# A change to a kernel

A Trainium2 kernel in raw Bass. Each change is traced through the code before it is run; then its result is given, and at the end why.

## The inputs

From the reference program:

~~~python
kernel_name = 'mk_recurrent_d1_jaxref_r4_9e49bf'
~~~

The reference program's inputs, by name, type and shape:

~~~text
L0_attn_hidden_states: float32 [4, 512, 512]
L0_attn_slope_rate: float32 [16, 1, 1]
L0_attn_w_qkv: float32 [6144, 512]
L0_attn_w_gate: float32 [2048, 512]
L0_attn_w_out: float32 [512, 2048]
L0_attn_norm_w: float32 [2048]
L0_ffn_router_weight: float32 [64, 512]
L0_ffn_router_bias: float32 [64]
L0_ffn_expert_bias: float32 [64, 512]
~~~

## The kernel

This version passes the check below. Parts that the changes do not touch are left out, as marked.

~~~python
from contextlib import ExitStack
import concourse.bass as bass
from concourse import mybir
from concourse.alu_op_type import AluOpType as ALU
F32 = mybir.dt.float32
F32R = mybir.dt.float32r
ACT = mybir.ActivationFunctionType
AX = mybir.AxisListType
P = 128
NBATCH, SEQ, HID = 4, 512, 512
NHEAD, HD = 16, 128
CH = 128
NCH = SEQ // CH
KC = HID // P
PAIRS = NHEAD // 2
NEXP, TOPK = 64, 8
VR = 2 * HD + NEXP
LN_EPS, RMS_EPS = 1e-5, 1e-6
FILLS = 8
LAST_FILLS = 10
LAST = PAIRS - 1
def lightning_block(nc: bass.Bass, x, wqk, wv, wg, wo, slope, norm_w, router_w, router_b, expert_b,
# ... lines 23 to 25 left out
    with ExitStack() as ctx:
        def sb(name, shape, dt=F32):
            return ctx.enter_context(nc.sbuf_tensor(name, shape, dt))
        def sem(name):
            return ctx.enter_context(nc.semaphore(name))
# ... lines 31 to 36 left out
        wv_hi = sb("wv_hi", [P, KC, VR], F32R)
        wv_lo = sb("wv_lo", [P, KC, VR], F32R)
# ... lines 39 to 44 left out
        q_t = sb("q_t", [P, 2, SEQ])
# ... lines 46 to 65 left out
        NEG_SLOPE, KEY_DECAY, BLOCK_DECAY = range(3)
# ... lines 67 to 71 left out
        expert_hi = sb("expert_hi", [2 * NEXP, HID], F32R)
        expert_lo = sb("expert_lo", [2 * NEXP, HID], F32R)
# ... lines 74 to 83 left out
        router_row = gated[:, 0, 0:KC * NEXP].rearrange("p (k e) -> p k e", k=KC)
        expert_row = gated[:, 1, :]
        res_row = land_v[:, :].rearrange("p (c h) -> p c h", c=2)
        def bank(name):
            return ctx.enter_context(nc.psum_tensor(name, [P, 512], F32))
# ... lines 89 to 92 left out
        head_ps = bank("head_ps")
        out_ps = [bank("out_ps0"), bank("out_ps1")]
        last_head_ps = proj_ps[0]
        def xt_bank(b, k):
            return (out_ps + [score_ps, kv_ps])[k] if b == 0 else out_ps[k % 2]
# ... lines 98 to 100 left out
        ffn_const_in = sem("ffn_const_in")
        first_h, first_l = sem("first_h"), sem("first_l")
        ffn_const_h, ffn_const_l = sem("ffn_const_h"), sem("ffn_const_l")
# ... lines 104 to 120 left out
        proj_done, proj_taken = sem("proj_done"), sem("proj_taken")
        turn_done, k_row_set = sem("turn_done"), sem("k_row_set")
        score_done, probs_set = sem("score_done"), sem("probs_set")
        q_decayed = sem("q_decayed")
        kv_done, state_set = sem("kv_done"), sem("state_set")
        head_done, gated_set = sem("head_done"), sem("gated_set")
# ... lines 127 to 132 left out
        bias_done, ffn_sum, ffn_silu = sem("bias_done"), sem("ffn_sum"), sem("ffn_silu")
        rms_done, rms_root, rms_step = sem("rms_done"), sem("rms_root"), sem("rms_step")
        scaled, summed, stored = sem("scaled"), sem("summed"), sem("stored")
        FFN_STEPS = 10
        LN_STEPS = NCH + 5
        RMS_STEPS = 5
        def fills_before(step, last):
            return FILLS * step + (LAST_FILLS - FILLS) * (step - NBATCH * LAST if last else 0)
        block = ctx.enter_context(nc.Block())
        @block.sync
        def _(sp):
            for c in range(NCH):
                sp.dma_start(acc[:, 0, c, :], x_t[0][:, c, :]).then_inc(x0_in[c], 16)
            sp.dma_start(land_a[:, :], wqk[0]).then_inc(wqk_in, 16)
            sp.dma_start(tab[:, :, :], tables).then_inc(const_in, 16)
            sp.dma_start(cols[:, :], columns).then_inc(const_in, 16)
            sp.dma_start(slopes[:, :], slope).then_inc(const_in, 16)
            sp.dma_start(norms[:, :], norm_w).then_inc(const_in, 16)
            sp.dma_start(land_v[:, :], wv[0]).then_inc(wv_in, 16)
            for b in range(1, NBATCH):
                sp.dma_start(acc[:, b, :, :], x_t[b]).then_inc(x_in[b], 16)
            sp.dma_start(router_row, router_w).then_inc(ffn_const_in, 16)
            sp.dma_start(router_bias[:, :], router_b).then_inc(ffn_const_in, 16)
            for half in range(2):
                sp.dma_start(expert_row[half * NEXP:(half + 1) * NEXP, :], expert_b).then_inc(ffn_const_in, 16)
            def load_gate_out(pair):
                sp.wait_ge(wqk_l, pair + 1)
                sp.dma_start(land_a[:, 0:1024], wg[pair]).then_inc(wg_in, 16)
                sp.dma_start(land_a[:, 1024:2048], wo[pair]).then_inc(wo_in, 16)
            load_gate_out(0)
            with sp.Fori(1, PAIRS) as pair:
                sp.wait_ge(wv_l, pair)
                sp.dma_start(land_v[:, :], wv[pair]).then_inc(wv_in, 16)
                sp.wait_ge(wg_l, pair)
                sp.wait_ge(wo_l, pair)
                sp.dma_start(land_a[:, :], wqk[pair]).then_inc(wqk_in, 16)
                load_gate_out(pair)
            def load_res(b, c):
                n = b * NCH + c
                if n >= NBATCH * NCH - 2:
                    sp.wait_ge(score_done, 2 * NBATCH * PAIRS)
                    dst = k_t[:, n % 2, :]
                else:
                    dst = res_row[:, n % 2, :]
                    if n >= 2:
                        sp.wait_ge(summed, n - 1)
                    else:
                        sp.wait_ge(wv_l, PAIRS)
                sp.dma_start(dst, x_t[b][:, c, :]).then_inc(res_in[n % 2], 16)
            sp.wait_ge(wg_l, PAIRS)
            sp.wait_ge(wo_l, PAIRS)
            sp.dma_start(ffn_row, x_t[0]).then_inc(ffn_in, 16)
            load_res(0, 0)
            load_res(0, 1)
            for b in range(NBATCH):
                for c in range(NCH):
                    n = b * NCH + c
                    sp.wait_ge(summed, n + 1)
                    sp.dma_start(out_t[b][:, c, :], acc[:, b, c, :]).then_inc(stored, 16)
                    if n + 2 < NBATCH * NCH - 2:
                        load_res((n + 2) // NCH, (n + 2) % NCH)
                if b + 1 < NBATCH:
                    sp.dma_start(ffn_row, x_t[b + 1]).then_inc(ffn_in, 16)
                if b == NBATCH - 2:
                    load_res(NBATCH - 1, 2)
                    load_res(NBATCH - 1, 3)
            sp.wait_ge(stored, 16 * NBATCH * NCH)
        @block.tensor
        def _(pe):
            def product(dst, w_hi, w_lo, m_hi, m_lo, first, last):
                pe.matmul(dst, w_hi, m_hi, start=first, stop=False)
                pe.matmul(dst, w_hi, m_lo, start=False, stop=False)
                return pe.matmul(dst, w_lo, m_hi, start=False, stop=last)
            def turn_rows(b, chunks):
                for k in chunks:
                    n = KC * b + k
                    if b >= 2 and k == 0:
                        pe.wait_ge(acc_set, NCH * (b - 1))
                    if n >= KC:
                        pe.wait_ge(xt_l, max(n - 1, KC))
                    for c in range(NCH):
                        if k == 0:
                            pe.wait_ge(ln_row, NCH * b + c + 1)
                        last = pe.transpose(xt_bank(b, k)[:, c * P:(c + 1) * P],
                                            acc[:, b, c, k * P:(k + 1) * P], ident)
                    last.then_inc(xt_turned, 1)
            def free_bank(base, fill, first):
                if not (first and fill < 2):
                    pe.wait_ge(proj_taken, base + fill - 1)
                return proj_ps[fill % 2]
            def project(base, b, fill, w_hi, w_lo, first, by_chunk=False):
                ps = free_bank(base, fill, first)
                for k in range(KC):
                    if by_chunk:
                        pe.wait_ge(xt_l, KC * b + k + 1)
                    cols_b = slice(b * SEQ, (b + 1) * SEQ)
                    last = product(ps[:, :], w_hi[:, k, :], w_lo[:, k, :], xt_hi[:, k, cols_b],
                                   xt_lo[:, k, cols_b], k == 0, k == KC - 1)
                last.then_inc(proj_done, 1)
            def project_v(base, b, half):
                ps = free_bank(base, 4 + half, False)
                for i in range(2):
                    tok = b * SEQ + (2 * half + i) * P
                    for k in range(KC):
                        last = product(ps[:, i * 256:(i + 1) * 256], xt_hi[:, k, tok:tok + P],
                                       xt_lo[:, k, tok:tok + P], wv_hi[:, k, 0:2 * HD],
                                       wv_lo[:, k, 0:2 * HD], k == 0, k == KC - 1)
                last.then_inc(proj_done, 1)
            def project_v_logits(base, b, tile):
                ps = free_bank(base, 4 + tile, False)
                tok = b * SEQ + tile * P
                for k in range(KC):
                    last = product(ps[:, 0:VR], xt_hi[:, k, tok:tok + P], xt_lo[:, k, tok:tok + P],
                                   wv_hi[:, k, :], wv_lo[:, k, :], k == 0, k == KC - 1)
                last.then_inc(proj_done, 1)
            def turn_and_score(step, base, h, first):
                pe.wait_ge(proj_taken, base + 2 * h + 2)
                if not (first and h == 0):
                    pe.wait_ge(k_row_set, 2 * step + h)
# ... lines 252 to 259 left out
                last.then_inc(score_done, 1)
            def kv_products(step, v_taken, h, first):
                pe.wait_ge(k_row_set, 2 * step + h + 1)
                pe.wait_ge(proj_taken, v_taken)
                if not (first and h == 0):
                    pe.wait_ge(state_set, (NCH - 1) * (2 * step + h))
                for c in range(NCH - 1):
                    last = pe.matmul(kv_ps[:, c * HD:(c + 1) * HD], k_row[:, h, c, :],
                                     v_row[:, c, h * HD:(h + 1) * HD], start=True, stop=True)
                last.then_inc(kv_done, 1)
            def head_output(step, h, first, ps=head_ps):
                pe.wait_ge(probs_set, 2 * step + h + 1)
                pe.wait_ge(q_decayed, 2 * step + h + 1)
                pe.wait_ge(state_set, (NCH - 1) * (2 * step + h + 1))
                if not (first and h == 0) and ps is head_ps:
                    pe.wait_ge(square_set, 2 * step + h)
                for c in range(NCH):
                    at = slice(c * CH, (c + 1) * CH)
                    last = pe.matmul(ps[:, at], v_row[:, c, h * HD:(h + 1) * HD], probs[:, h, c, :],
                                     start=True, stop=c == 0)
                    if c:
                        last = pe.matmul(ps[:, at], state[:, c - 1, :], q_t[:, h, at],
                                         start=False, stop=True)
                last.then_inc(head_done, 1)
            def output_projection(step, pair_after, first):
                pe.wait_ge(gate_l, 2 * step + 2)
                pe.wait_ge(wo_l, pair_after)
                for c in range(NCH):
                    if not (first and c < 2):
                        pe.wait_ge(acc_set, NCH * step + c - 1)
                    at = slice(c * P, (c + 1) * P)
                    for h in range(2):
                        last = product(out_ps[c % 2][:, :], gate_hi[:, h, at], gate_lo[:, h, at],
                                       wo_hi[:, h, :], wo_lo[:, h, :], h == 0, h == 1)
                    last.then_inc(out_done, 1)
            def turn_top(b):
                pe.wait_ge(ffn_step, FFN_STEPS * (b + 1))
                for c in range(NCH):
                    last = pe.transpose(turn_ps[:, c * P:(c + 1) * P],
                                        top_parts[:, c, :, :].rearrange("p s e -> p (s e)").bitcast(F32), ident)
                last.then_inc(top_turned, 1)
            def bias_products(b):
                pe.wait_ge(top_set, b + 1)
                for c in range(NCH):
                    if c >= 2:
                        pe.wait_ge(ffn_sum, NCH * b + c - 1)
                    else:
                        pe.wait_ge(acc_set, NCH * (NBATCH * LAST + b))
                    pe.matmul(out_ps[c % 2][:, :], top_t[:, c, :], expert_hi[:, :], start=True, stop=False)
                    pe.matmul(out_ps[c % 2][:, :], top_t[:, c, :], expert_lo[:, :], start=False,
                              stop=True).then_inc(bias_done, 1)
            def sum_squares(b):
                pe.wait_ge(square_used, 2 * (NBATCH * LAST + b + 1))
                pe.wait_ge(top_set, b + 1)
                for c in range(NCH):
                    tok = b * SEQ + c * P
                    last = pe.matmul(turn_ps[:, c:c + 1], acc_sq[:, tok:tok + P], cols[:, 1:2],
                                     start=True, stop=True)
                last.then_inc(rms_done, 1)
            def step_of(pair, b, peel_first=False, peel_last=False):
                step = NBATCH * pair + b
                first = peel_first and b == 0
                base = fills_before(step, peel_last)
                gate = (LAST_FILLS if peel_last else FILLS) - 2
                if b == 0 and not first:
                    pe.wait_ge(wqk_l, pair + 1)
                if first:
                    pe.wait_ge(first_l, 1)
                project(base, b, 0, wqk_hi[:, 0], wqk_lo[:, 0], first, by_chunk=peel_first)
                if not first:
                    head_output(step - 1, 1, False)
                if first:
                    pe.wait_ge(wqk_l, 1)
                project(base, b, 1, wqk_hi[:, 1], wqk_lo[:, 1], first)
                project(base, b, 2, wqk_hi[:, 2], wqk_lo[:, 2], first)
                if peel_last and b:
                    sum_squares(b - 1)
                if not first:
                    if peel_last and b:
                        pe.wait_ge(ffn_sum, NCH * b)
                    output_projection(step - 1, pair if b == 0 else pair + 1, first=peel_first and b == 1)
                if peel_last and b:
                    pe.wait_ge(rms_root, b)
                turn_and_score(step, base, 0, first)
                project(base, b, 3, wqk_hi[:, 3], wqk_lo[:, 3], first)
                if b == 0:
                    pe.wait_ge(wv_l, pair + 1)
                if peel_last:
                    if b == 0:
                        pe.wait_ge(ffn_const_l, 2)
                    project_v_logits(base, b, 0)
                    project_v_logits(base, b, 1)
                    turn_and_score(step, base, 1, first)
                    project_v_logits(base, b, 2)
                    project_v_logits(base, b, 3)
                else:
                    project_v(base, b, 0)
                    turn_and_score(step, base, 1, first)
                    project_v(base, b, 1)
                if b == 0:
                    pe.wait_ge(wg_l, pair + 1)
                project(base, b, gate, wg_hi[:, 0], wg_lo[:, 0], first)
                turn_next = peel_first and b + 1 < NBATCH
                if turn_next:
                    turn_rows(b + 1, (0, 1))
                kv_products(step, base + gate, 0, first)
                project(base, b, gate + 1, wg_hi[:, 1], wg_lo[:, 1], first)
                if turn_next:
                    turn_rows(b + 1, (2, 3))
                if peel_last:
                    turn_top(b)
                kv_products(step, base + gate, 1, first)
                head_output(step, 0, first)
                if peel_last:
                    bias_products(b)
            pe.wait_ge(const_in, 64)
            turn_rows(0, range(KC))
            for b in range(NBATCH):
                step_of(0, b, peel_first=True)
            with pe.Fori(1, LAST) as pair:
                for b in range(NBATCH):
                    step_of(pair, b)
            for b in range(NBATCH):
                step_of(LAST, b, peel_last=True)
            head_output(NBATCH * PAIRS - 1, 1, False, ps=last_head_ps)
            sum_squares(NBATCH - 1)
            output_projection(NBATCH * PAIRS - 1, PAIRS, first=False)
        @block.scalar
        def _(act):
            def decays(pair):
                act.wait_ge(cols_set, pair + 1)
                for h in range(2):
                    head = pair_cols[:, h, NEG_SLOPE:NEG_SLOPE + 1]
                    act.activation(decay[:, h, 0, :], lag, ACT.Exp, scale=head)
                    last = act.activation(decay[:, h, 1, :], query_pos, ACT.Exp, scale=head)
                last.then_inc(decay_exp, 1)
            def split_hi(src, hi, arrived, done, pair):
                act.wait_ge(arrived, 16 * (pair + 1))
                act.activation(hi, src, ACT.Copy).then_inc(done, 1)
            def first_part(lo, hi):
                act.wait_ge(wqk_in, 16)
                return act.activation(wqk_hi[:, lo:hi, :, :].rearrange("p a k o -> p (a k o)"),
                                      land_a[:, lo * KC * HD:hi * KC * HD], ACT.Copy)
            def wqk_part(pair):
                split_hi(land_a[:, :], wqk_hi[:, :, :, :].rearrange("p a k o -> p (a k o)"), wqk_in, wqk_h, pair)
            def wv_part(pair):
                split_hi(land_v[:, :].rearrange("p (k o) -> p k o", k=KC), wv_hi[:, :, 0:2 * HD], wv_in, wv_h, pair)
            def wg_part(pair):
                split_hi(land_a[:, 0:1024], wg_hi[:, :, :, :].rearrange("p a k o -> p (a k o)"), wg_in, wg_h, pair)
            def wo_part(pair):
                split_hi(land_a[:, 1024:2048], wo_hi[:, :, :].rearrange("p a f -> p (a f)"), wo_in, wo_h, pair)
            def root_std(b):
                act.wait_ge(ln_stat, LN_STEPS * b + NCH)
                act.activation(newton[:, 0, :], mean_var[:, NCH * b:NCH * (b + 1), 1], ACT.Sqrt,
                               bias=eps[:, 0:1]).then_inc(ln_std, 1)
            def xt_hi_part(b, chunks):
                for k in chunks:
                    n = KC * b + k
                    act.wait_ge(xt_turned, n + 1)
                    act.activation(xt_hi[:, k, b * SEQ:(b + 1) * SEQ], xt_bank(b, k)[:, :],
                                   ACT.Copy).then_inc(xt_h, 1)
            def take(base, fill, dst, func, scale=1.0):
                act.wait_ge(proj_done, base + fill + 1)
                act.activation(dst, proj_ps[fill % 2][:, :], func, scale=scale).then_inc(proj_taken, 1)
            def take_v_logits(base, b, tile):
                act.wait_ge(proj_done, base + 4 + tile + 1)
                ps = proj_ps[tile % 2]
                if b:
                    act.wait_ge(ffn_step, FFN_STEPS * b)
                act.activation(score[:, tile, :], ps[:, 2 * HD:VR], ACT.Copy).then_inc(logit_taken, 1)
                act.activation(v_row[:, tile, :], ps[:, 0:2 * HD], ACT.Silu).then_inc(proj_taken, 1)
            def take_k_rows(pair, step, h, first):
                act.wait_ge(turn_done, 2 * step + h + 1)
                if not first:
                    act.wait_ge(kv_done, 2 * step + h - 1)
                act.activation(k_row[:, h, :, :].rearrange("p c d -> p (c d)"), turn_ps[:, 0:(NCH - 1) * HD],
                               ACT.Copy, scale=pair_cols[:, h, KEY_DECAY:KEY_DECAY + 1]).then_inc(k_row_set, 1)
            def gated_hi(step, h, pair, first, ps=head_ps):
                act.wait_ge(gated_set, 2 * step + h + 1)
                if not (first and h == 0):
                    act.wait_ge(square_used, 2 * step + h)
                act.activation(square[:, :], ps[:, :], ACT.Square).then_inc(square_set, 1)
                if not first:
                    act.wait_ge(out_done, NCH * step)
                act.wait_ge(norm_set, pair + 1)
                act.activation(gate_hi[:, h, :], gated[:, h, :], ACT.Copy,
                               scale=pair_norm[:, h:h + 1]).then_inc(gate_h, 1)
            def exp_scores(b):
                act.wait_ge(ffn_step, FFN_STEPS * b + 3)
                act.activation(score[:, :, :], score[:, :, :], ACT.Exp).then_inc(score_exp, 1)
            def silu_ffn(b):
                for c in range(NCH):
                    act.wait_ge(ffn_sum, NCH * b + c + 1)
                    act.activation(ffn_row[:, c, :], ffn_row[:, c, :], ACT.Silu).then_inc(ffn_silu, 1)
            def root_rms(b):
                act.wait_ge(rms_done, b + 1)
                if b:
                    act.wait_ge(rms_step, RMS_STEPS * b)
                act.activation(rms[:, :], turn_ps[:, 0:NCH], ACT.Sqrt, bias=eps[:, 1:2],
                               scale=1.0 / (NHEAD * HD))
                act.activation(rms_base[:, :], turn_ps[:, 0:NCH], ACT.Identity, bias=eps[:, 1:2],
                               scale=1.0 / (NHEAD * HD)).then_inc(rms_root, 1)
            def step_of(pair, b, peel_first=False, peel_last=False):
                step = NBATCH * pair + b
                first = peel_first and b == 0
                last_first = peel_first and b == 1
                base = fills_before(step, peel_last)
                gate = (LAST_FILLS if peel_last else FILLS) - 2
                for h in range(2):
                    if not first:
                        act.wait_ge(head_done, 2 * step + h - 1)
                    take(base, 2 * h, q_t[:, h, :], ACT.Silu)
                    if h == 0 and not first:
                        gated_hi(step - 1, 1, pair if b else pair - 1, last_first)
                    if h == 1:
                        if peel_last and b:
                            root_rms(b - 1)
                        if b == 0 and not first:
                            act.wait_ge(proj_done, FILLS * step)
                            wg_part(pair)
                        take_k_rows(pair, step, 0, first)
                    if not first:
                        act.wait_ge(score_done, 2 * step + h - 1)
                    take(base, 2 * h + 1, k_t[:, h, :], ACT.Silu)
                if peel_first and b + 1 < NBATCH:
                    root_std(b + 1)
                if b == 0 and not first:
                    act.wait_ge(out_done, NCH * step)
                    wo_part(pair)
                if not first:
                    act.wait_ge(head_done, 2 * step)
                if peel_last:
                    take_v_logits(base, b, 0)
                    take_v_logits(base, b, 1)
# ... lines 494 to 496 left out
                    exp_scores(b)
                else:
                    take(base, 4, v_row[:, 0:2, :].rearrange("p c d -> p (c d)"), ACT.Silu)
                    take_k_rows(pair, step, 1, first)
                    take(base, 5, v_row[:, 2:4, :].rearrange("p c d -> p (c d)"), ACT.Silu)
                if b == NBATCH - 1 and not peel_last:
                    act.wait_ge(proj_done, FILLS * step + 6)
                    wqk_part(pair + 1)
                    wv_part(pair + 1)
                if first:
                    act.wait_ge(ffn_const_l, 2)
                else:
                    act.wait_ge(gate_l, 2 * step - 1)
                take(base, gate, gated[:, 0, :], ACT.Tanh, 0.5)
                if peel_first and b + 1 < NBATCH:
                    xt_hi_part(b + 1, (0, 1))
                if not first:
                    act.wait_ge(gate_l, 2 * step)
                take(base, gate + 1, gated[:, 1, :], ACT.Tanh, 0.5)
                if peel_first and b + 1 < NBATCH:
                    xt_hi_part(b + 1, (2, 3))
                gated_hi(step, 0, pair, first)
                if peel_last:
                    silu_ffn(b)
                if b == NBATCH - 1 and not peel_last:
                    act.wait_ge(probs_set, 2 * step + 2)
                    act.wait_ge(q_decayed, 2 * step + 2)
                    decays(pair + 1)
            act.wait_ge(eps_set, 2)
            act.preload_act_table(ACT.Sqrt)
            root_std(0)
            first_part(0, 1).then_inc(first_h, 1)
            first_part(1, 4).then_inc(wqk_h, 1)
            xt_hi_part(0, range(KC))
            act.wait_ge(setup_v, 2)
            act.activation(key_decay, key_decay, ACT.Exp).then_inc(setup_a, 1)
            act.activation(block_decay, neg_slope, ACT.Exp, scale=float(CH)).then_inc(setup_a, 1)
            decays(0)
            wv_part(0)
            act.wait_ge(ffn_const_in, 64)
            act.activation(wv_hi[:, :, 2 * HD:VR], router_row, ACT.Copy).then_inc(ffn_const_h, 1)
            act.activation(expert_hi[:, :], expert_row, ACT.Copy).then_inc(ffn_const_h, 1)
            wg_part(0)
            wo_part(0)
            for b in range(NBATCH):
                step_of(0, b, peel_first=True)
            with act.Fori(1, LAST) as pair:
                for b in range(NBATCH):
                    step_of(pair, b)
            for b in range(NBATCH):
                step_of(LAST, b, peel_last=True)
            gated_hi(NBATCH * PAIRS - 1, 1, LAST, False, ps=last_head_ps)
            root_rms(NBATCH - 1)
        @block.gpsimd
        def _(pool):
            pool.memset(eps[:, 0:1], LN_EPS).then_inc(eps_set, 1)
            pool.memset(eps[:, 1:2], RMS_EPS).then_inc(eps_set, 1)
            pool.memset(acc_sq[:, :], 0.0).then_inc(sq_zeroed, 1)
            pool.wait_ge(sq_zeroed, 1)
            def mask_decay(pair):
                pool.wait_ge(decay_exp, pair + 1)
                for h in range(2):
                    last = pool.tensor_tensor(decay[:, h, 0, :], decay[:, h, 0, :], mask, ALU.mult)
                last.then_inc(decay_set, 1)
            def step_of(pair, b, peel_first=False):
                step = NBATCH * pair + b
                if b == 0:
                    mask_decay(pair)
                cols_b = acc_sq[:, b * SEQ:(b + 1) * SEQ]
                for h in range(2):
                    pool.wait_ge(square_set, 2 * step + h + 1)
                    if not (peel_first and b == 0 and h == 0):
                        pool.wait_ge(square_used, 2 * step + h)
                    pool.tensor_tensor(cols_b, cols_b, square[:, :], ALU.add).then_inc(square_used, 1)
            pool.wait_ge(const_in, 64)
            for b in range(NBATCH):
                step_of(0, b, peel_first=True)
            with pool.Fori(1, PAIRS) as pair:
                for b in range(NBATCH):
                    step_of(pair, b)
        @block.vector
        def _(dve):
            def split_lo(src, hi, lo, hi_done, done, pair):
                dve.wait_ge(hi_done, pair + 1)
                dve.tensor_tensor(lo, src, hi.bitcast(F32), ALU.subtract).then_inc(done, 1)
            def first_part(lo, hi):
                return dve.tensor_tensor(wqk_lo[:, lo:hi, :, :].rearrange("p a k o -> p (a k o)"),
                                         land_a[:, lo * KC * HD:hi * KC * HD],
                                         wqk_hi[:, lo:hi, :, :].rearrange("p a k o -> p (a k o)").bitcast(F32),
                                         ALU.subtract)
            def wqk_part(pair):
                split_lo(land_a[:, :], wqk_hi[:, :, :, :].rearrange("p a k o -> p (a k o)"),
                         wqk_lo[:, :, :, :].rearrange("p a k o -> p (a k o)"), wqk_h, wqk_l, pair)
            def wv_part(pair):
                split_lo(land_v[:, :].rearrange("p (k o) -> p k o", k=KC), wv_hi[:, :, 0:2 * HD],
                         wv_lo[:, :, 0:2 * HD], wv_h, wv_l, pair)
            def wg_part(pair):
                split_lo(land_a[:, 0:1024], wg_hi[:, :, :, :].rearrange("p a k o -> p (a k o)"),
                         wg_lo[:, :, :, :].rearrange("p a k o -> p (a k o)"), wg_h, wg_l, pair)
            def wo_part(pair):
                split_lo(land_a[:, 1024:2048], wo_hi[:, :, :].rearrange("p a f -> p (a f)"),
                         wo_lo[:, :, :].rearrange("p a f -> p (a f)"), wo_h, wo_l, pair)
# ... lines 599 to 609 left out
            def normalise(b):
                at = LN_STEPS * b
                if b:
                    dve.wait_ge(x_in[b], 16)
                    dve.wait_ge(ln_stat, at)
                for c in range(NCH):
                    if b == 0:
                        dve.wait_ge(x0_in[c], 16)
                    dve.bn_stats(stats[:, c, :], acc[:, b, c, :]).then_inc(stats_in, 1)
                dve.wait_ge(stats_in, NCH * (b + 1))
                for c in range(NCH):
                    dve.bn_aggr(mean_var[:, NCH * b + c, :], stats[:, c, :]).then_inc(ln_stat, 1)
                dve.wait_ge(ln_stat, at + NCH)
                dve.tensor_scalar(newton[:, 1, :], mean_var[:, NCH * b:NCH * (b + 1), 1], LN_EPS, None,
                                  ALU.add).then_inc(base_set, 1)
                dve.wait_ge(base_set, b + 1)
                dve.wait_ge(ln_std, b + 1)
                refine(rstd[:, NCH * b:NCH * (b + 1)], newton[:, 0, :], newton[:, 1, :], newton[:, 2, :],
                       ln_stat, at + NCH)
                for c in range(NCH):
                    n = NCH * b + c
                    dve.tensor_scalar(acc[:, b, c, :], acc[:, b, c, :], mean_var[:, n, 0:1], rstd[:, n:n + 1],
                                      ALU.subtract, ALU.mult).then_inc(ln_row, 1)
            def xt_lo_part(b, chunks):
                for k in chunks:
                    n = KC * b + k
                    dve.wait_ge(xt_h, n + 1)
                    at = slice(b * SEQ, (b + 1) * SEQ)
                    dve.tensor_tensor(xt_lo[:, k, at], xt_bank(b, k)[:, :], xt_hi[:, k, at].bitcast(F32),
                                      ALU.subtract).then_inc(xt_l, 1)
            def add_output(step, b, first, tiles=range(NCH)):
                for c in tiles:
                    dve.wait_ge(out_done, NCH * step + c + 1)
                    dst = acc[:, b, c, :]
                    if first:
                        dve.tensor_copy(dst, out_ps[c % 2][:, :]).then_inc(acc_set, 1)
                    else:
                        dve.wait_ge(acc_set, NCH * step + c - 3)
                        dve.tensor_tensor(dst, dst, out_ps[c % 2][:, :], ALU.add).then_inc(acc_set, 1)
            def decay_scores(pair, step, h, first):
# ... lines 650 to 653 left out
                dve.tensor_tensor(probs[:, h, :, :], score_ps[:, :].rearrange("p (c m) -> p c m", c=NCH),
                                  decay[:, h, 0, :].unsqueeze(1).broadcast_to(shape), ALU.mult).then_inc(probs_set, 1)
                late = q_t[:, h, CH:SEQ].rearrange("p (c m) -> p c m", m=CH)
                dve.tensor_tensor(late, late, decay[:, h, 1, :].unsqueeze(1).broadcast_to([P, NCH - 1, CH]),
                                  ALU.mult).then_inc(q_decayed, 1)
            def states(pair, step, h, first):
                dve.wait_ge(kv_done, 2 * step + h + 1)
                if not (first and h == 0):
                    dve.wait_ge(head_done, 2 * step + h)
                at = (NCH - 1) * (2 * step + h)
                dve.tensor_copy(state[:, 0, :], kv_ps[:, 0:HD]).then_inc(state_set, 1)
                for c in range(1, NCH - 1):
                    dve.wait_ge(state_set, at + c)
                    dve.scalar_tensor_tensor(state[:, c, :], state[:, c - 1, :],
                                             pair_cols[:, h, BLOCK_DECAY:BLOCK_DECAY + 1],
                                             kv_ps[:, c * HD:(c + 1) * HD], ALU.mult, ALU.add).then_inc(state_set, 1)
            def gate_head(step, taken, h, first, ps=head_ps):
                dve.wait_ge(head_done, 2 * step + h + 1)
                dve.wait_ge(proj_taken, taken)
                dve.scalar_tensor_tensor(gated[:, h, :], gated[:, h, :], 1.0, ps[:, :], ALU.add,
                                         ALU.mult).then_inc(gated_set, 1)
                dve.wait_ge(gate_h, 2 * step + h + 1)
                if not first:
                    dve.wait_ge(out_done, NCH * step)
                dve.scalar_tensor_tensor(gate_lo[:, h, :], gated[:, h, :], pair_norm[:, h:h + 1],
                                         gate_hi[:, h, :].bitcast(F32), ALU.mult, ALU.subtract).then_inc(gate_l, 1)
            def route(b):
                at = FFN_STEPS * b
                largest, total, whole = (ffn_small[:, i, :] for i in range(3))
                if b == 0:
                    dve.wait_ge(ffn_const_in, 64)
                dve.wait_ge(logit_taken, NCH * (b + 1))
                dve.tensor_tensor(score[:, :, :], score[:, :, :],
# ... lines 687 to 691 left out
                dve.tensor_tensor(score[:, :, :], score[:, :, :],
                                  largest.unsqueeze(2).broadcast_to([P, NCH, NEXP]),
                                  ALU.subtract).then_inc(ffn_step, 1)
                dve.wait_ge(score_exp, b + 1)
                for c in range(NCH):
# ... lines 697 to 702 left out
                dve.wait_ge(ffn_step, at + 5)
                dve.tensor_tensor(rest[:, :, :], score[:, :, :], rest[:, :, :], ALU.subtract).then_inc(ffn_step, 1)
                dve.wait_ge(ffn_step, at + 6)
                dve.tensor_tensor(rest[:, :, :], rest[:, :, :], whole.unsqueeze(2).broadcast_to([P, NCH, NEXP]),
# ... lines 707 to 713 left out
                dve.tensor_tensor(top_parts[:, :, 1, :], rest[:, :, :], top_parts[:, :, 0, :].bitcast(F32),
                                  ALU.subtract).then_inc(ffn_step, 1)
            def ffn_rows(b):
                dve.wait_ge(ffn_in, 16 * (b + 1))
                for c in range(NCH):
                    n = NCH * b + c
                    dve.tensor_scalar(ffn_row[:, c, :], ffn_row[:, c, :], mean_var[:, n, 0:1], rstd[:, n:n + 1],
                                      ALU.subtract, ALU.mult).then_inc(ffn_xn, 1)
            def take_top(b):
                dve.wait_ge(top_turned, b + 1)
                if b:
                    dve.wait_ge(bias_done, NCH * b)
                dve.tensor_copy(top_t[:, :, :].rearrange("e c t -> e (c t)"), turn_ps[:, :]).then_inc(top_set, 1)
            def sum_ffn(b):
                dve.wait_ge(ffn_step, FFN_STEPS * (b + 1))
                for c in range(NCH):
                    n = NCH * b + c
                    dve.wait_ge(bias_done, n + 1)
                    dve.wait_ge(ffn_xn, n + 1)
                    dve.scalar_tensor_tensor(ffn_row[:, c, :], ffn_row[:, c, :], ffn_small[:, 3, c:c + 1],
                                             out_ps[c % 2][:, :], ALU.mult, ALU.add).then_inc(ffn_sum, 1)
            def rms_scale(b):
                dve.wait_ge(rms_root, b + 1)
                refine(ffn_small[:, 0, :], rms[:, :], rms_base[:, :], ffn_small[:, 1, :], rms_step, RMS_STEPS * b)
            def finish(b, c):
                n = NCH * b + c
                dst = acc[:, b, c, :]
                dve.wait_ge(ffn_silu, n + 1)
                dve.wait_ge(acc_set, NCH * (NBATCH * LAST + b) + c + 1)
                dve.scalar_tensor_tensor(dst, dst, ffn_small[:, 0, c:c + 1], ffn_row[:, c, :], ALU.mult,
                                         ALU.mult).then_inc(scaled, 1)
                dve.wait_ge(scaled, n + 1)
                dve.wait_ge(res_in[n % 2], 16 * (n // 2 + 1))
                res = k_t if n >= NBATCH * NCH - 2 else res_row
                dve.tensor_tensor(dst, dst, res[:, n % 2, :], ALU.add).then_inc(summed, 1)
            def step_of(pair, b, peel_first=False, peel_last=False):
                step = NBATCH * pair + b
                first = peel_first and b == 0
                last_first = peel_first and b == 1
                base = fills_before(step, peel_last)
                if not first:
                    gate_head(step - 1, base, 1, last_first)
                    if b == 0:
                        take_norm(pair)
                    if peel_last and b:
                        rms_scale(b - 1)
                    add_output(step - 1, (b - 1) % NBATCH, peel_first)
                if peel_first and b == NBATCH - 1:
                    dve.wait_ge(xt_turned, KC * NBATCH)
                    dve.memset(acc[:, b, :, :], 0.0).then_inc(acc_zeroed, 1)
                    dve.wait_ge(acc_zeroed, 1)
                if b == 0 and not first:
                    wg_part(pair)
                if b == 0:
                    dve.wait_ge(decay_set, pair + 1)
                decay_scores(pair, step, 0, first)
                if peel_last and b:
                    for c in range(NCH):
                        finish(b - 1, c)
                if b == 0 and not first:
                    wo_part(pair)
                if peel_first and b + 1 < NBATCH:
                    normalise(b + 1)
                decay_scores(pair, step, 1, first)
                if peel_last:
                    route(b)
                if b == NBATCH - 1 and not peel_last:
                    wqk_part(pair + 1)
                if peel_first and b + 1 < NBATCH:
                    xt_lo_part(b + 1, (0, 1))
                states(pair, step, 0, first)
                if peel_last:
                    take_top(b)
                if b == NBATCH - 1 and not peel_last:
                    wv_part(pair + 1)
                if peel_first and b + 1 < NBATCH:
                    xt_lo_part(b + 1, (2, 3))
                states(pair, step, 1, first)
                if b == NBATCH - 1 and not peel_last:
                    take_cols(pair + 1)
                if peel_last:
                    ffn_rows(b)
                gate_head(step, base + (LAST_FILLS if peel_last else FILLS) - 1, 0, first)
                if peel_last:
                    sum_ffn(b)
            def take_cols(pair):
                if isinstance(pair, int) and pair == 0:
                    dve.wait_ge(setup_a, 2)
                else:
                    dve.wait_ge(k_row_set, 2 * NBATCH * pair)
                    dve.wait_ge(state_set, 2 * (NCH - 1) * NBATCH * pair)
                dve.tensor_copy(pair_cols[:, :, :], all_cols[:, bass.ds(2 * pair, 2), :]).then_inc(cols_set, 1)
            def take_norm(pair):
                if not (isinstance(pair, int) and pair == 0):
                    dve.wait_ge(gate_l, 2 * NBATCH * pair)
                dve.tensor_copy(pair_norm[:, :], half_norm[:, bass.ds(2 * pair, 2)]).then_inc(norm_set, 1)
# ... lines 810 to 814 left out
            first_part(1, 4).then_inc(wqk_l, 1)
            dve.wait_ge(const_in, 64)
            dve.tensor_scalar(neg_slope, slopes[:, :], -1.0, None, ALU.mult).then_inc(setup_v, 1)
            dve.wait_ge(setup_v, 1)
            dve.tensor_scalar(key_decay, neg_slope, cols[:, 0:1], None, ALU.mult).then_inc(setup_v, 1)
            dve.tensor_scalar(half_norm[:, :], norms[:, :], 0.5, None, ALU.mult).then_inc(setup_v, 1)
            dve.wait_ge(setup_v, 3)
            take_cols(0)
            take_norm(0)
            wv_part(0)
            dve.wait_ge(ffn_const_h, 2)
            dve.tensor_tensor(wv_lo[:, :, 2 * HD:VR], router_row, wv_hi[:, :, 2 * HD:VR].bitcast(F32),
                              ALU.subtract).then_inc(ffn_const_l, 1)
            dve.tensor_tensor(expert_lo[:, :], expert_row, expert_hi[:, :].bitcast(F32),
                              ALU.subtract).then_inc(ffn_const_l, 1)
            wg_part(0)
            wo_part(0)
            for b in range(NBATCH):
                step_of(0, b, peel_first=True)
            with dve.Fori(1, LAST) as pair:
                for b in range(NBATCH):
                    step_of(pair, b)
            for b in range(NBATCH):
                step_of(LAST, b, peel_last=True)
            gate_head(NBATCH * PAIRS - 1, fills_before(NBATCH * PAIRS, True), 1, False, ps=last_head_ps)
            rms_scale(NBATCH - 1)
            for c in range(NCH):
                add_output(NBATCH * PAIRS - 1, NBATCH - 1, False, tiles=(c,))
                finish(NBATCH - 1, c)
def kernel(L0_attn_hidden_states, L0_attn_slope_rate, L0_attn_w_qkv, L0_attn_w_gate, L0_attn_w_out,
           L0_attn_norm_w, L0_ffn_router_weight, L0_ffn_router_bias, L0_ffn_expert_bias):
    import numpy as np
    import concourse.bacc as bacc
    from concourse.bass_utils import run_bass_kernel_spmd
    f32 = np.float32
    tok = NBATCH * SEQ
    qkv = np.asarray(L0_attn_w_qkv).reshape(PAIRS, 2, 3, HD, KC, P)
    gate = np.asarray(L0_attn_w_gate).reshape(PAIRS, 2, HD, KC, P)
    w_out = np.asarray(L0_attn_w_out).reshape(HID, PAIRS, 2, HD)
    n = np.arange(P)[:, None]
    m = np.arange(CH)[None, :]
    arrays = {
        "x": np.asarray(L0_attn_hidden_states).reshape(tok, HID),
        "wqk": qkv[:, :, 0:2].transpose(0, 5, 1, 2, 4, 3).reshape(PAIRS, P, 4 * KC * HD),
        "wv": qkv[:, :, 2].transpose(0, 4, 3, 1, 2).reshape(PAIRS, P, KC * 2 * HD),
        "wg": gate.transpose(0, 4, 1, 3, 2).reshape(PAIRS, P, 2 * KC * HD),
        "wo": w_out.transpose(1, 3, 2, 0).reshape(PAIRS, P, 2 * HID),
        "slope": np.repeat(np.asarray(L0_attn_slope_rate).reshape(1, NHEAD), P, axis=0),
# ... lines 863 to 871 left out
    args = [nc.dram_tensor(k + "_dram", v.shape, mybir.dt.from_np(v.dtype), kind="ExternalInput").ap()
            for k, v in arrays.items()]
    out = nc.dram_tensor("out_dram", (tok, HID), F32, kind="ExternalOutput").ap()
# ... lines 875 to 878 left out
~~~

## The check

Each version is built for the chip and then run in the instruction-level simulator with its race detector on. The run must end, and the outputs must be finite and agree with the reference within bounds. A version can fail by a data race, a semaphore race, a deadlock, NaN or inf, wrong values, a read of memory that it has not written, or a refusal by the build. The simulator fills memory that was never written with NaN and refuses most reads of bytes that still belong to an earlier tile.

## Change 1, to the kernel above

~~~diff
--- before.py
+++ after.py
@@ -298,9 +298,9 @@
                     last = pe.transpose(turn_ps[:, c * P:(c + 1) * P],
                                         top_parts[:, c, :, :].rearrange("p s e -> p (s e)").bitcast(F32), ident)
                 last.then_inc(top_turned, 1)
-            def bias_products(b):
+            def bias_products(b, tiles):
                 pe.wait_ge(top_set, b + 1)
-                for c in range(NCH):
+                for c in tiles:
                     if c >= 2:
                         pe.wait_ge(ffn_sum, NCH * b + c - 1)
                     else:
@@ -331,6 +331,8 @@
                 if first:
                     pe.wait_ge(wqk_l, 1)
                 project(base, b, 1, wqk_hi[:, 1], wqk_lo[:, 1], first)
+                if peel_last and b:
+                    bias_products(b - 1, (2, 3))
                 project(base, b, 2, wqk_hi[:, 2], wqk_lo[:, 2], first)
                 if peel_last and b:
                     sum_squares(b - 1)
@@ -366,12 +368,12 @@
                 project(base, b, gate + 1, wg_hi[:, 1], wg_lo[:, 1], first)
                 if turn_next:
                     turn_rows(b + 1, (2, 3))
+                kv_products(step, base + gate, 1, first)
                 if peel_last:
                     turn_top(b)
-                kv_products(step, base + gate, 1, first)
                 head_output(step, 0, first)
                 if peel_last:
-                    bias_products(b)
+                    bias_products(b, (0, 1))
             pe.wait_ge(const_in, 64)
             turn_rows(0, range(KC))
             for b in range(NBATCH):
@@ -382,7 +384,9 @@
             for b in range(NBATCH):
                 step_of(LAST, b, peel_last=True)
             head_output(NBATCH * PAIRS - 1, 1, False, ps=last_head_ps)
+            bias_products(NBATCH - 1, (2, 3))
             sum_squares(NBATCH - 1)
+            pe.wait_ge(ffn_sum, NCH * NBATCH)
             output_projection(NBATCH * PAIRS - 1, PAIRS, first=False)
         @block.scalar
         def _(act):
@@ -447,8 +451,8 @@
             def exp_scores(b):
                 act.wait_ge(ffn_step, FFN_STEPS * b + 3)
                 act.activation(score[:, :, :], score[:, :, :], ACT.Exp).then_inc(score_exp, 1)
-            def silu_ffn(b):
-                for c in range(NCH):
+            def silu_ffn(b, tiles):
+                for c in tiles:
                     act.wait_ge(ffn_sum, NCH * b + c + 1)
                     act.activation(ffn_row[:, c, :], ffn_row[:, c, :], ACT.Silu).then_inc(ffn_silu, 1)
             def root_rms(b):
@@ -468,11 +472,20 @@
                 for h in range(2):
                     if not first:
                         act.wait_ge(head_done, 2 * step + h - 1)
-                    take(base, 2 * h, q_t[:, h, :], ACT.Silu)
+                    if not (first and h == 1):
+                        take(base, 2 * h, q_t[:, h, :], ACT.Silu)
                     if h == 0 and not first:
                         gated_hi(step - 1, 1, pair if b else pair - 1, last_first)
+                    if first and h == 1:
+                        wv_part(0)
+                        act.wait_ge(ffn_const_in, 64)
+                        act.activation(wv_hi[:, :, 2 * HD:VR], router_row, ACT.Copy).then_inc(ffn_const_h, 1)
+                        act.activation(expert_hi[:, :], expert_row, ACT.Copy).then_inc(ffn_const_h, 1)
+                        wg_part(0)
+                        take(base, 2, q_t[:, 1, :], ACT.Silu)
                     if h == 1:
                         if peel_last and b:
+                            silu_ffn(b - 1, (2, 3))
                             root_rms(b - 1)
                         if b == 0 and not first:
                             act.wait_ge(proj_done, FILLS * step)
@@ -481,6 +494,8 @@
                     if not first:
                         act.wait_ge(score_done, 2 * step + h - 1)
                     take(base, 2 * h + 1, k_t[:, h, :], ACT.Silu)
+                if first:
+                    wo_part(0)
                 if peel_first and b + 1 < NBATCH:
                     root_std(b + 1)
                 if b == 0 and not first:
@@ -517,7 +532,7 @@
                     xt_hi_part(b + 1, (2, 3))
                 gated_hi(step, 0, pair, first)
                 if peel_last:
-                    silu_ffn(b)
+                    silu_ffn(b, (0, 1))
                 if b == NBATCH - 1 and not peel_last:
                     act.wait_ge(probs_set, 2 * step + 2)
                     act.wait_ge(q_decayed, 2 * step + 2)
@@ -532,12 +547,6 @@
             act.activation(key_decay, key_decay, ACT.Exp).then_inc(setup_a, 1)
             act.activation(block_decay, neg_slope, ACT.Exp, scale=float(CH)).then_inc(setup_a, 1)
             decays(0)
-            wv_part(0)
-            act.wait_ge(ffn_const_in, 64)
-            act.activation(wv_hi[:, :, 2 * HD:VR], router_row, ACT.Copy).then_inc(ffn_const_h, 1)
-            act.activation(expert_hi[:, :], expert_row, ACT.Copy).then_inc(ffn_const_h, 1)
-            wg_part(0)
-            wo_part(0)
             for b in range(NBATCH):
                 step_of(0, b, peel_first=True)
             with act.Fori(1, LAST) as pair:
@@ -546,6 +555,7 @@
             for b in range(NBATCH):
                 step_of(LAST, b, peel_last=True)
             gated_hi(NBATCH * PAIRS - 1, 1, LAST, False, ps=last_head_ps)
+            silu_ffn(NBATCH - 1, (2, 3))
             root_rms(NBATCH - 1)
         @block.gpsimd
         def _(pool):
@@ -667,11 +677,12 @@
                     dve.scalar_tensor_tensor(state[:, c, :], state[:, c - 1, :],
                                              pair_cols[:, h, BLOCK_DECAY:BLOCK_DECAY + 1],
                                              kv_ps[:, c * HD:(c + 1) * HD], ALU.mult, ALU.add).then_inc(state_set, 1)
-            def gate_head(step, taken, h, first, ps=head_ps):
+            def gate_head(step, taken, h, ps=head_ps):
                 dve.wait_ge(head_done, 2 * step + h + 1)
                 dve.wait_ge(proj_taken, taken)
                 dve.scalar_tensor_tensor(gated[:, h, :], gated[:, h, :], 1.0, ps[:, :], ALU.add,
                                          ALU.mult).then_inc(gated_set, 1)
+            def gate_split(step, h, first):
                 dve.wait_ge(gate_h, 2 * step + h + 1)
                 if not first:
                     dve.wait_ge(out_done, NCH * step)
@@ -724,9 +735,9 @@
                 if b:
                     dve.wait_ge(bias_done, NCH * b)
                 dve.tensor_copy(top_t[:, :, :].rearrange("e c t -> e (c t)"), turn_ps[:, :]).then_inc(top_set, 1)
-            def sum_ffn(b):
+            def sum_ffn(b, tiles):
                 dve.wait_ge(ffn_step, FFN_STEPS * (b + 1))
-                for c in range(NCH):
+                for c in tiles:
                     n = NCH * b + c
                     dve.wait_ge(bias_done, n + 1)
                     dve.wait_ge(ffn_xn, n + 1)
@@ -752,17 +763,27 @@
                 last_first = peel_first and b == 1
                 base = fills_before(step, peel_last)
                 if not first:
-                    gate_head(step - 1, base, 1, last_first)
+                    gate_head(step - 1, base, 1)
+                    gate_split(step - 1, 1, last_first)
                     if b == 0:
                         take_norm(pair)
                     if peel_last and b:
+                        sum_ffn(b - 1, (2, 3))
+                    add_output(step - 1, (b - 1) % NBATCH, peel_first)
+                    if peel_last and b:
                         rms_scale(b - 1)
-                    add_output(step - 1, (b - 1) % NBATCH, peel_first)
                 if peel_first and b == NBATCH - 1:
                     dve.wait_ge(xt_turned, KC * NBATCH)
                     dve.memset(acc[:, b, :, :], 0.0).then_inc(acc_zeroed, 1)
                     dve.wait_ge(acc_zeroed, 1)
-                if b == 0 and not first:
+                if first:
+                    wv_part(0)
+                    dve.wait_ge(ffn_const_h, 2)
+                    dve.tensor_tensor(wv_lo[:, :, 2 * HD:VR], router_row, wv_hi[:, :, 2 * HD:VR].bitcast(F32),
+                                      ALU.subtract).then_inc(ffn_const_l, 1)
+                    dve.tensor_tensor(expert_lo[:, :], expert_row, expert_hi[:, :].bitcast(F32),
+                                      ALU.subtract).then_inc(ffn_const_l, 1)
+                if b == 0:
                     wg_part(pair)
                 if b == 0:
                     dve.wait_ge(decay_set, pair + 1)
@@ -770,7 +791,7 @@
                 if peel_last and b:
                     for c in range(NCH):
                         finish(b - 1, c)
-                if b == 0 and not first:
+                if b == 0:
                     wo_part(pair)
                 if peel_first and b + 1 < NBATCH:
                     normalise(b + 1)
@@ -791,11 +812,12 @@
                 states(pair, step, 1, first)
                 if b == NBATCH - 1 and not peel_last:
                     take_cols(pair + 1)
+                gate_head(step, base + (LAST_FILLS if peel_last else FILLS) - 1, 0)
                 if peel_last:
                     ffn_rows(b)
-                gate_head(step, base + (LAST_FILLS if peel_last else FILLS) - 1, 0, first)
+                gate_split(step, 0, first)
                 if peel_last:
-                    sum_ffn(b)
+                    sum_ffn(b, (0, 1))
             def take_cols(pair):
                 if isinstance(pair, int) and pair == 0:
                     dve.wait_ge(setup_a, 2)
@@ -821,14 +843,6 @@
             dve.wait_ge(setup_v, 3)
             take_cols(0)
             take_norm(0)
-            wv_part(0)
-            dve.wait_ge(ffn_const_h, 2)
-            dve.tensor_tensor(wv_lo[:, :, 2 * HD:VR], router_row, wv_hi[:, :, 2 * HD:VR].bitcast(F32),
-                              ALU.subtract).then_inc(ffn_const_l, 1)
-            dve.tensor_tensor(expert_lo[:, :], expert_row, expert_hi[:, :].bitcast(F32),
-                              ALU.subtract).then_inc(ffn_const_l, 1)
-            wg_part(0)
-            wo_part(0)
             for b in range(NBATCH):
                 step_of(0, b, peel_first=True)
             with dve.Fori(1, LAST) as pair:
@@ -836,7 +850,9 @@
                     step_of(pair, b)
             for b in range(NBATCH):
                 step_of(LAST, b, peel_last=True)
-            gate_head(NBATCH * PAIRS - 1, fills_before(NBATCH * PAIRS, True), 1, False, ps=last_head_ps)
+            gate_head(NBATCH * PAIRS - 1, fills_before(NBATCH * PAIRS, True), 1, ps=last_head_ps)
+            gate_split(NBATCH * PAIRS - 1, 1, False)
+            sum_ffn(NBATCH - 1, (2, 3))
             rms_scale(NBATCH - 1)
             for c in range(NCH):
                 add_output(NBATCH * PAIRS - 1, NBATCH - 1, False, tiles=(c,))
~~~

### Trace

1. Hunks in order.
 - PE `bias_products(b, tiles)`: `out_ps`, `bias_done`, `ffn_sum`.
 - PE `step_of`: tiles (2, 3) of batch b-1 run after fill 1 of the next step.
 - PE `step_of` end: `turn_top` (`turn_ps`) goes behind `kv_products(..., 1, ...)`; `bias_products(b, (0, 1))` closes the step.
 - PE tail: `bias_products(NBATCH - 1, (2, 3))` after the final `head_output`, and `wait_ge(ffn_sum, 16)`.
 - ACT: `silu_ffn` split; weight splits of pair 0 (`wv_hi`, `expert_hi`, `wg_hi`, `wo_hi`) move inside the first step; tail silu added.
 - DVE: `gate_head`/`gate_split` separated; `sum_ffn` split; `rms_scale` behind `add_output`; lo splits of pair 0 move inside the first step; `ffn_rows` between gate head and split.

2. Can the moved pair-0 splits deadlock? ACT takes fills 0 and 1, then `wv_part(0)`, the constants, `wg_part(0)`, then fill 2. PE fill 0 needs `first_l` and `xt_l`; fill 1 needs `wqk_l` 1, from `first_part(1, 4)`, still ahead of the DVE step. `wg_in` needs the SP DMA after `wqk_l` 1. DVE waits `wv_h`, `ffn_const_h` 2, `wg_h`, all now issued by ACT before its fill-2 take. PE meanwhile reaches `turn_and_score` h=0 with `proj_taken` 2, already met by fills 0 and 1. ACT `wo_part(0)` precedes `root_std(1)`, and DVE `wo_part` precedes `normalise(1)`. No cycle.

3. Are constants still read before `gated` is overwritten? `router_row` and `expert_row` alias `gated`. ACT's first gate take waits `ffn_const_l` 2, which DVE now posts at the start of its first step. PE reads `wv_lo` after `wv_l` 1 and the logit columns after `ffn_const_l` 2. Closed.

4. Does the `turn_top` move cycle? PE `kv_products` h=1 waits `state_set` 3*(2*step+1), from `states` h=0, and `k_row_set` 2*step+2. DVE finishes `states` h=0 before waiting in `take_top` for `top_turned`. PE then runs `turn_top`, and `head_output` h=0 posts the `head_done` that `states` h=1 needs. The `k_row_set` wait also covers ACT's read of `turn_ps`. Closed.

5. Counts for b=0 at step 28 and b=1 at step 29. PE posts `bias_done` 1, 2 at the end of step 28. DVE posts `ffn_sum` 1, 2 after `gate_split(28, 0)`. In step 29 PE waits `ffn_sum` 1 for c=2 and 2 for c=3, so each `out_ps` bank has been read before it is overwritten. DVE `sum_ffn(0, (2, 3))` waits `bias_done` 3, 4. `take_top(1)` waits `bias_done` 4 before replacing `top_t`. PE waits `ffn_sum` 4 before `output_projection(28)`. Tile order stays n = 0..15, so the silu and `finish` thresholds keep their meaning.

6. Cycle check for step 29: DVE `add_output` needs `out_done` from PE, which needs `ffn_sum` 4, posted before it by DVE. `rms_scale` needs `rms_root` 1; ACT does silu tiles 2 and 3, then `root_rms` with `rms_done` 1, posted by PE before the output projection. PE needs `rms_root` 1 before `turn_and_score`; ACT needs nothing later. Closed. The body of `refine` is left out; `normalise` also reads its result directly after it.

7. `ffn_rows` versus reload: the next `ffn_row` DMA waits `summed` of every tile of the batch, and `finish` waits `ffn_silu` n+1. `sum_ffn` waits `ffn_xn` n+1. `gate_split` waits `gate_h`, which follows ACT's read of `gated`. Closed.

8. Tail: what did the removed waits of tiles 2 and 3 cover before `head_output(31, 1, ps=last_head_ps)`? `last_head_ps = proj_ps[0]`. Step 31 has base 8*31 + 2*3 = 254, gate = 8. Fill 8 lands in `proj_ps[8 % 2]` = `proj_ps[0]`, and ACT reads it in `take(base, gate, gated[:, 0, :], ACT.Tanh, 0.5)`, raising `proj_taken` to 254+9 = 263.

9. Which PE wait demands 263? `project(gate + 1)` waits base+fill-1 = 254+9-1 = 262. `kv_products` waits `base + gate` = 262 in both calls. Neither includes the fill-8 take, which is the 263rd.

10. Final `head_output` waits: `probs_set` 64, `q_decayed` 64, `state_set` 192. The `square_set` wait is skipped because `ps is head_ps` is false. `state_set` 192 comes from DVE `states(31, 1)`, which precedes `gate_head(31, 0)`, where `proj_taken` 254+9 = 263 is waited. So DVE has not observed the take at that point.

11. Other indirect paths: `turn_top` waits `ffn_step` 40, `bias_products(3, (0, 1))` waits `top_set` 4 and `acc_set` 4*31 = 124. These descend from `route` and `take_top`, whose printed ACT dependency is `score_exp` 4, issued before the gate take in ACT's queue. `head_output(31, 0)` needs `square_set` 62, from `gated_hi(30, 1)`, earlier still. Parts of `route` and `decay_scores` are left out; their printed lines supply no wait on the take.

12. In the earlier version `bias_products(3)` c=2 waited `ffn_sum` 13, which follows `gate_head(31, 0)` and so `proj_taken` 263, before the final head. Now that wait comes in `bias_products(NBATCH - 1, (2, 3))`, one line after the final `head_output`. The write to `proj_ps[0]` by PE and the ACT read of the fill-8 result are left unordered. The Trainium skill's page on PSUM says two engines on one bank and quadrant collide without any hardware arbitration, so distance in time is no ordering.

13. Earlier heads are unaffected: they write `head_ps` and wait `square_set`. Fill 9 uses `proj_ps[1]`, which the final head does not touch. The remaining tail (`ffn_sum` 16, `rms_done` 4, `square_used` 64) ends without a cycle.

14. Weighing: no deadlock, count or value fault was found. The one fault is the final head's write into `proj_ps[0]` against ACT's Tanh read, unordered since the `ffn_sum` 13 wait moved behind it. In practice ACT probably reads early, so values would survive, but a detector that looks for ordering should report a data race.

Verdict before the run: it fails with a data race (chance of passing: 14 in 100).

### Result

The version failed with a data race.

~~~text
PsumBankConflict: PSUM bank conflict (core 0): PE WRITE(proj_ps0) and the earlier Activation READ(proj_ps0) both use PSUM bank 0, partitions 0-31, and nothing orders them: the earlier instruction is Activation instruction #578 and engine PE is only synchronized with Activation instructions through #577.
Prior Instruction I-3909 : ACT Activation wait:S[proj_done]>=263 out=[dt.float32@gated_set:[[1024, 128], [1, 512]]] in=[dt.float32@proj_ps0_set:[[512, 128], [1, 512]], 0, 0.5, 0] func=ActivationFunctionType.Tanh  update:S[proj_taken]++1
Current Instruction I-3060 :  PE Matmult wait:S[state_set]>=192 out=[dt.float32@proj_ps0_set:[[512, 128], [1, 128]]] in=[dt.float32@probs_set+512:[[1024, 128], [1, 128]], dt.float32@v_row_set+128:[[1024, 128], [1, 128]]] start_tensor_calc=True stop_tensor_calc=True tile_size=(128, 128) tile_position=(0, 0) 
~~~

## Trying a fix

Steps 8 to 12 found it: the message pairs ACT's fill-8 `Tanh` read (#578, `proj_done` 263) with PE's final head write (`state_set` 192); PE is synchronized only through #577. Restore `proj_taken` 263, `fills_before(NBATCH * PAIRS, True) - 1`, just before that write, the only head using `proj_ps[0]`.

~~~diff
--- before.py
+++ after.py
@@ -384,4 +384,5 @@
             for b in range(NBATCH):
                 step_of(LAST, b, peel_last=True)
+            pe.wait_ge(proj_taken, fills_before(NBATCH * PAIRS, True) - 1)
             head_output(NBATCH * PAIRS - 1, 1, False, ps=last_head_ps)
             bias_products(NBATCH - 1, (2, 3))
~~~

`fills_before(32, True)` is 264, so the wait asks for 263, raised when the fill-8 read completes. ACT needs only `proj_done` 263 and `gate_l` 61 for it, both posted without the final head, so no cycle appears. The later 264th increment comes from ACT behind the counted ones, so the count does not race. The remaining risk is a second fault in the moved tail or in lines left out; the printed counts there agree. Chance of passing: 87 in 100.

The patched version passed the check.

The run confirms that the added order closes the reported fault; the patched version was not run on a chip. It cures it: the head's write now follows the last reader. It gives up no part of the change, only that unsafe overlap. "ACT needs only" holds for the take's own waits; work queued ahead on ACT waits too, in print never for the final head. No other printed place needs mending.

## Why change 1 failed

The rule that decides the case is in the message: accesses of two engines to one PSUM bank and the same partitions must be ordered by synchronization. The Trainium skill's PSUM page adds that the chip does not arbitrate them. The hazard is therefore real on a chip if the accesses overlap; whether they would was not run. Before the change, the `ffn_sum` wait of tile 2, ahead of the final head, protected these lines.

The trace in hindsight. The forecast was right, and steps 8 to 10 and 12 decided it. Step 11 is wrong in a detail: `acc_set` 124 comes from `add_output(30, ...)`, not from `route` or `take_top`, and `route` prints a second ACT dependency, `logit_taken` 16. Both rest on ACT work queued before the fill-8 take, so its conclusion stands. Step 13 is too broad: the very first head skips its `square_set` wait, having no earlier head to protect. The patched version passes with one wait added, so the moved splits, `turn_top` and the `ffn_sum` counts of steps 2 to 7 passed together in the simulator; no run tested each alone. Steps 6 and 11 leaned partly on left-out lines of `refine`, `route` and `decay_scores`, as they said. Step 14's "ACT probably reads early" is a guess, not run.

To carry over. When work is moved past a write to a PSUM bank, list the waits that move with it and check that the write is still ordered, directly or through other engines, after every earlier access that another engine makes to the same bank and partitions, whatever name the code gives the bank there.
